# A change to a kernel

A Trainium2 kernel in Tile for eight cores. Each change is traced through the code before it is run; then its result is given, and at the end why.

## The inputs

From the reference program:

~~~python
kernel_name = 'mk_conv_attn_hybrid_d2_conv_nhwc768_r4_7e7bc7'
~~~

The reference program's inputs, by name, type and shape, before any split over the cores:

~~~text
x: bfloat16 [8, 32, 32, 192]
L0_conv_qkv_w: bfloat16 [192, 576]
L0_conv_qkv_b: bfloat16 [576]
L0_conv_proj_w: bfloat16 [192, 192]
L0_conv_proj_b: bfloat16 [192]
L0_conv_rel_pos_h: bfloat16 [63, 16]
L0_conv_rel_pos_w: bfloat16 [63, 16]
L1_attn_Wq: bfloat16 [192, 192]
L1_attn_bq: bfloat16 [192]
L1_attn_Wk: bfloat16 [192, 192]
L1_attn_bk: bfloat16 [192]
L1_attn_Wv: bfloat16 [192, 192]
L1_attn_bv: bfloat16 [192]
L1_ffn_W1: bfloat16 [16, 192, 192]
L1_ffn_b1: bfloat16 [16, 192]
L1_ffn_W2: bfloat16 [16, 192, 192]
L1_ffn_b2: bfloat16 [16, 192]
L1_ffn_Wg: bfloat16 [16, 192]
L1_ffn_bg: bfloat16 [16]
~~~

## The kernel

This version passes the check below. Parts that the changes do not touch are left out, as marked.

~~~python
import ml_dtypes
import numpy as np
from contextlib import ExitStack
import concourse.bass as bass
from concourse import mybir
from concourse.kernels.custom_comms.mesh import tile_mesh_allgather_device
BF = mybir.dt.bfloat16
F32 = mybir.dt.float32
U32 = mybir.dt.uint32
ACTF = mybir.ActivationFunctionType
OP = mybir.AluOpType
def input_shard_spec():
    return {"x": (("core_a", "core_b", "hbm"), None, None, None)}
def consts_np():
    c = {}
    c["ident"] = np.eye(128)
    oha = np.zeros((128, 8, 128))
    for kt in range(8):
        for q in range(128):
            m = (q % 4) * 4 + kt % 4
            for j in range(4):
                oha[32 * j + 16 + m, kt, q] = 1.0
# ... lines 23 to 52 left out
GROUP = [list(range(8))]
R_LO, R_HI = 1e-30, 1e25
def kernel(tc, ins, outs):
    nc = tc.nc
    V, S, G, T, SY = nc.vector, nc.scalar, nc.gpsimd, nc.tensor, nc.sync
# ... lines 58 to 60 left out
    with ExitStack() as es:
# ... lines 62 to 67 left out
        dp = es.enter_context(tc.tile_pool(name="dp", bufs=1, space=bass.MemoryType.DRAM))
        def sb(name, shape, dt=BF, tag=None):
            return big.tile(shape, dt, name=name, tag=tag or name)
        ph = {"on": True, "n": 0}
        def mtile(shape, dt, name):
            ph["n"] += 1
            if ph["on"] and ph["n"] % 3 == 0:
                return scp.tile(shape, dt, tag="m3", name=name)
            return mp.tile(shape, dt, tag="m", name=name)
        def m32(name="m"):
            return mtile([128, 512], F32, name)
        def m16(name="mb"):
            return mtile([128, 1024], BF, name)
        ses = es.enter_context(ExitStack())
        scp = ses.enter_context(tc.psum_pool(name="scp", bufs=1))
        mses = es.enter_context(ExitStack())
        mses.enter_context(tc.manual_schedule(engines={mybir.EngineType.PE}))
        xsb = sb("xsb", [128, 8, 192])
        xv = x[0].rearrange("h w c -> (h w) c").rearrange("(p t) c -> p t c", p=128)
        def const(name, shape):
            arr = cnp[name].astype(ml_dtypes.bfloat16)
            d = nc.inline_tensor(arr, name="c_" + name)
            t = cp.tile(shape, BF, name="k_" + name)
            return d, t
# ... lines 92 to 112 left out
        gmA = cp.tile([128, 192], F32, name="gmA")
        gmB = cp.tile([64, 192], F32, name="gmB")
# ... lines 115 to 121 left out
        eps5 = cp.tile([128, 1], F32, name="eps5")
        V.memset(eps5[:], 1e-5)
        wtmp = cp.tile([128, 1], F32, name="wtmp")
        S.preload_act_table_set("natural_log_exp_and_others")
        S.activation(wtmp[:], eps5[:], ACTF.Exp)
        ZZ = sb("ZZ", [128, 12288], tag="Z")
        ZA = ZZ[:, 0:8192].rearrange("p (a b c d e) -> p a b c d e", a=8, b=4, c=2, d=4)
        ZB = ZZ[:, 8192:12288].rearrange("p (a b c) -> p a b c", a=32, b=4)
        V.memset(ZZ[:, 8192:12288].bitcast(U32), 0)
        V.memset(ZZ[:, 0:4096].bitcast(U32), 0)
        def pad_alloc(name):
            pa = sb(name + "pA", [128, 3, 4, 32])
            pb = sb(name + "pB", [65, 3, 4, 32])
            G.memset(pa[:].rearrange("p g j c -> p (g j c)").bitcast(U32), 0)
            G.memset(pb[:].rearrange("p g j c -> p (g j c)").bitcast(U32), 0)
            return pa, pb
        def pad_fill(p, a, b, off):
            G.tensor_copy(p[0][:, :, :, 0:16], a[:, off:off + 192].rearrange("p (g j c) -> p g j c", g=3, j=4))
            G.tensor_copy(p[1][:, :, :, 0:16], b[:, off:off + 192].rearrange("p (g j c) -> p g j c", g=3, j=4))
# ... lines 141 to 143 left out
        mhalf = cp.tile([128, 8], F32, name="mhalf")
# ... lines 145 to 152 left out
        KV = sb("KV", [128, 6144], tag="X1")
# ... lines 154 to 161 left out
        ones1 = cp.tile([1, 128], BF, name="ones1")
        G.memset(ones1[:], 1.0)
        px = scp.tile([128, 1024], F32, tag="sc3", name="px")
# ... lines 165 to 170 left out
        def fill_rel():
            zc = sb("zc", [128, 2048], tag="X2")
            mh = scp.tile([128, 1024], F32, tag="sc2", name="mh")
# ... lines 174 to 191 left out
        stA = wk.tile([128, 2, 6], F32, tag="gst", name="gstA")
        stB = wk.tile([128, 2, 6], F32, tag="gst", name="gstB")
        gs = wk.tile([128, 4], F32, tag="gs", name="gs")
        for h in range(2):
            V.bn_stats(stA[:, h, :], xTA[:, h * 512:h * 512 + 512])
        mvA = wk.tile([128, 2], F32, tag="gmv", name="mvA")
# ... lines 198 to 200 left out
        mvB = wk.tile([128, 2], F32, tag="gmv", name="mvB")
# ... lines 202 to 206 left out
        gps = up.tile([128, 512], F32, tag="u", name="gps")
# ... lines 208 to 211 left out
        def norm_coef(n, ps, nm):
            g = wk.tile([128, 2], F32, tag="ngg", name="ngg" + nm)
            V.tensor_copy(g[0:n, :], ps)
            var = wk.tile([128, 1], F32, tag="ngv", name="ngv" + nm)
            V.scalar_tensor_tensor(var[0:n, :], g[0:n, 0:1], g[0:n, 0:1], g[0:n, 1:2], OP.mult, OP.subtract)
            lv = wk.tile([128, 1], F32, tag="ngl", name="ngl" + nm)
            S.activation(lv[0:n, :], var[0:n, :], ACTF.Ln, scale=-1.0, bias=eps5[0:n, :])
            rs = wk.tile([128, 1], F32, tag="ngr", name="ngr" + nm)
            S.activation(rs[0:n, :], lv[0:n, :], ACTF.Exp, scale=-0.5)
            nb = wk.tile([128, 1], F32, tag="ngb", name="ngb" + nm)
            V.scalar_tensor_tensor(nb[0:n, :], g[0:n, 0:1], -1.0, rs[0:n, :], OP.mult, OP.mult)
            return rs, nb
        wm = scp.tile([128, 1024], F32, tag="sc2", name="wm")
        def keep_warm(n, dst=None):
            d = wm if dst is None else dst
            for i in range(n):
                T.matmul(d[:, 0:512], lhsT=ident[:], rhs=w1A[:, 0:512], start=True, stop=True)
# ... lines 229 to 235 left out
        def q_alloc(nm):
            return [[[sb("%s%d%d%d" % (nm, v, a, b), [128, 3, 512], tag="Q%d%d" % (a, b + 2 * v)) for b in range(2)] for a in range(2)]
                    for v in range(2)]
        Qa = q_alloc("Qa")
        def proj_T(dst_ps, w, g, sA_, sB_, blk):
            c = slice(blk * 512, blk * 512 + 512)
            T.matmul(dst_ps, lhsT=w[0][:, g].rearrange("p j c -> p (j c)"), rhs=sA_[:, c], start=True, stop=False)
            T.matmul(dst_ps, lhsT=w[1][:, g].rearrange("p j c -> p (j c)"), rhs=sB_[:, c], start=False, stop=True)
        def k1(g, blk):
            c = slice(blk * 512, blk * 512 + 512)
            for v in range(2):
                ps = m32("k1ps")
                proj_T(ps[:], wk_[v], g, xnA, xnB, blk)
                V.tensor_tensor(Ka[v][:, g, c], ps[:], oh[v][:, c], OP.add)
        def q1_parts(g, blk, first=False):
# ... lines 251 to 253 left out
            def p0():
                ps = m32("q1ps")
                proj_T(ps[:], wq, g, xnA, xnB, blk)
                st["q"] = wk.tile([128, 512], BF, tag="qT", name="qT")
                ev(st["q"][:], ps[:])
# ... lines 259 to 275 left out
            def pb():
                qT = st["q"]
                rb = m32("rb")
                for qh in range(32):
                    rq = qT[:].rearrange("p (t q) -> p t q", t=4)[:, :, 4 * qh:4 * qh + 4]
                    ro = rb[:].rearrange("p (t q) -> p t q", t=4)[:, :, 4 * qh:4 * qh + 4]
                    T.matmul(ro, lhsT=ZB[:, qh].rearrange("p j m -> p (j m)"), rhs=rq, start=True, stop=True)
                st["w"] = wk.tile([128, 512], BF, tag="RW", name="RW")
                ev(st["w"][:], rb[:])
            return [p0, pb, lambda: pa(0), lambda: pa(1)]
        def vproj(dst, sA_, sB_, wvA, wvB, t0):
            ps = m32("vps")
            for u in range(2):
                c = slice((t0 + u) * 128, (t0 + u) * 128 + 128)
                o = ps[:, u * 192:u * 192 + 192]
                T.matmul(o, lhsT=sA_[:, c], rhs=wvA, start=True, stop=False)
                T.matmul(o, lhsT=sB_[:, c], rhs=wvB, start=False, stop=True)
            V.tensor_copy(dst[:, t0:t0 + 2, :, 0:16], ps[:, 0:384].rearrange("p (t h c) -> p t h c", t=2, h=12))
# ... lines 294 to 297 left out
        class Stream:
            def __init__(self):
                self.kind = {}
                self.cur = None
                self.pool = scp
                self.seq = [("sc2", 2, False), ("sc3", 2, True)]
                self.dense = False
                self.warm = (1, 0)
                self.hist = []
                self.ready = []
            def start(self, seq):
                self.flush()
                self.seq = seq
                self.warm = (2, 0)
            def bank(self, u):
                tag, w, _ = self.seq[0]
                if self.cur is None:
                    self.cur = self.pool.tile([128, w * 512], F32, tag=tag, name="sct")
                    self.pt = pp.tile([128, w * 512], BF, tag="P2", name="P")
                    self.units = []
                b = len(self.units)
                self.units.append((u, self.cur[:, b * 512:b * 512 + 512], self.pt[:, b * 512:b * 512 + 512]))
                if len(self.units) == w:
                    self.flush()
            def flush(self):
                if self.cur is None:
                    return
                w = len(self.units) * 512
                scores, scale, _ = self.kind[self.units[0][0][2]]
                if not self.seq[0][2]:
                    keep_warm(self.warm[1 if self.dense else 0], self.cur)
                scores(self.units)
                S.activation(self.pt[:, 0:w], self.cur[:, 0:w], ACTF.Exp, scale=scale)
                self.hist.append(self.units)
                self.cur = None
                end = self.seq[0][2]
                self.seq = self.seq[1:] + self.seq[:1]
                if end:
                    bgd.per += 1
                    u, bgd.urgent = bgd.urgent, []
                    self.emit_av(2)
                    for f in u:
                        f()
                    if bgd.two:
                        bgd.light(2)
                        bgd.dr += 1
                        self.dense = bgd.heavy(1 + bgd.dr % 2) > 0
                    else:
                        n = bgd.begin()
                        bgd.run(n)
                        self.dense = n > 0 and bgd.per % 2 == 0
            def emit_av(self, keep):
                while len(self.hist) > keep:
                    self.ready += self.hist.pop(0)
                while len(self.ready) >= 4 or (keep == 0 and self.ready):
                    k = self.ready[0][0][2]
                    b = [u for u in self.ready[:4] if u[0][2] == k]
                    self.kind[k][2](b)
                    self.ready = self.ready[len(b):]
            def drain(self):
                self.flush()
                self.emit_av(0)
                bgd.run_urgent()
        class Background:
            def __init__(self):
# ... lines 363 to 365 left out
                self.urgent = []
                self.two = False
                self.per = 0
                self.at = {}
                self.L, self.D = [], []
                self.dr = 0
                self.tail = False
                self.alt = False
                self.cur = None
            def ready(self, g):
                k, lag = g
                if k == "slot":
                    return len(free) > lag
                return k in self.at and self.per >= self.at[k] + lag
            def light(self, limit):
                n = 0
                for ch in self.L:
                    if n >= limit:
                        break
                    while ch and isinstance(ch[0], tuple) and self.ready(ch[0]):
                        ch.pop(0)
                    if ch and not isinstance(ch[0], tuple):
                        ch.pop(0)()
                        n += 1
                self.L = [c for c in self.L if c]
            def heavy(self, limit):
                n = 0
                while n < limit:
                    if self.cur is None:
                        c = [ch for ch in self.D if self.ready(ch[0])]
                        if not c:
                            return n
                        self.cur = c[0]
# ... lines 399 to 401 left out
                    n += 1
                    if not self.cur:
                        self.cur = None
                return n
            def run_urgent(self):
                u, self.urgent = self.urgent, []
                for f in u:
                    f()
            def add(self, fns, n):
                self.q += list(fns)
                self.rate = len(self.q) / float(max(n, 1))
            def begin(self):
                if not self.q:
                    self.credit = 0.0
                    return 0
                self.credit = min(self.credit + self.rate, 8.0)
                n = min(int(self.credit), 3)
                self.credit -= n
                return n
            def run(self, n):
                while self.q and n > 0:
                    if isinstance(self.q[0], tuple):
                        if self.q[0] not in done:
                            return
                        self.q.pop(0)
                        continue
                    self.q.pop(0)()
                    n -= 1
            def flush(self):
                self.run_urgent()
                while self.q:
                    f = self.q.pop(0)
                    if not isinstance(f, tuple):
                        f()
        free = [("X1", 0), ("X1", 1), ("X2", 0), ("X2", 1)]
        bgd = Background()
        rcall = sb("rcall", [128, 192], F32)
        def norm_o(g, n, U, O, rc, key):
            nt = n // 128
            ub = wk.tile([128, 512], BF, tag="ub", name="ub", bufs=6)
            V.tensor_copy(ub[:, 0:n], U[:, 0:n])
            def rest():
                tp = m16("utp")
                for tl in range(nt):
                    T.transpose(tp[:, tl * 128:(tl + 1) * 128], ub[:, tl * 128:(tl + 1) * 128], ident[:])
                tv = tp[:, 0:n].rearrange("p (t j c) -> p t j c", t=nt, j=4)
                r4 = rc.rearrange("p (t j o) -> p t j o", t=nt, j=4)
                V.reciprocal(r4, tv[:, :, :, 16:17])
                V.tensor_tensor(O[:, 0:nt, g * 64:(g + 1) * 64].rearrange("p t (j c) -> p t j c", j=4),
                                tv[:, :, :, 0:16], r4.to_broadcast([128, nt, 4, 16]), OP.mult)
                done.add(key)
                bgd.at[key] = bgd.per
            bgd.urgent.append(rest)
        FIRST = [(0, 0), (0, 1), (0, 2), (1, 0)]
        def make_av(kind, Va, blocks, Os, rc0):
            U = {}
            st = {"k": 0}
            def av(units):
                for i in range(max(len(u[0][1]) for u in units)):
                    for (u, _, p) in units:
                        j, segs, _k = u
                        if i >= len(segs):
                            continue
                        blk, g, kt = segs[i]
                        off, n = blocks[blk]
                        key = (blk, g)
                        shared = kind == 2 and key in FIRST
                        if key not in U:
                            if kind == 2:
                                if "t" not in st:
                                    st["t"] = up.tile([128, 512], F32, tag="u", name="U2")
                                h = st["k"] % 4
                                st["k"] += 1
                                U[key] = [st["t"][:, h * 128:h * 128 + 128], 0]
                            else:
                                U[key] = [up.tile([128, 512], F32, tag="u", name="U"), 0]
                        ent = U[key]
                        T.matmul(ent[0][32 * j:32 * j + 32, 0:n], lhsT=Va[:, kt, 4 * g + j, :], rhs=p[:, i * n:(i + 1) * n],
                                 start=(kt == 0 and (not shared or key == FIRST[0])), stop=(kt == 7 and (not shared or key == FIRST[-1])))
                        ent[1] += 1
                        if ent[1] == 32 and (not shared or key == FIRST[-1]):
                            for k2 in (FIRST if shared else [key]):
                                b2, gg = k2
                                c = rc0 + (blocks[b2][0] // 128) * 12 + gg * 4 * (n // 128)
                                norm_o(gg, n, U[k2][0], Os[b2], rcall[:, c:c + 4 * (n // 128)], (kind, b2, gg))
                                del U[k2]
            return av
        t1 = sb("t1", [128, 8, 192], F32)
        def layernorm(t, tts, dst):
            n = len(tts)
            mv = wk.tile([128, 4, 2], F32, tag="lmv", name="lmv")
            for i, tt in enumerate(tts):
                st = wk.tile([128, 6], F32, tag="lst", name="lst")
                V.bn_stats(st[:], t[:, tt, :])
                V.bn_aggr(mv[:, i, :], st[:])
            ve = wk.tile([128, 4], F32, tag="lve", name="lve")
            V.tensor_scalar(ve[:, 0:n], mv[:, 0:n, 1], 1e-5, None, OP.add)
            rs = wk.tile([128, 4], F32, tag="lrs", name="lrs")
            G.tensor_tensor(rs[:, 0:n], ve[:, 0:n], mhalf[:, 0:n], OP.pow)
            nb = wk.tile([128, 4], F32, tag="lnb", name="lnb")
            V.scalar_tensor_tensor(nb[:, 0:n], mv[:, 0:n, 0], -1.0, rs[:, 0:n], OP.mult, OP.mult)
            for i, tt in enumerate(tts):
                V.tensor_scalar(dst(i), t[:, tt, :], rs[:, i:i + 1], nb[:, i:i + 1], OP.mult, OP.add)
        def to_T(src, dA, dB, co, nt):
            tp = m16("ttp")
            n = nt * 128
            for tl in range(nt):
                T.transpose(tp[:, tl * 128:(tl + 1) * 128], src(tl)[:, 0:128], ident[:])
            for tl in range(nt):
                T.transpose(tp[0:64, 512 + tl * 128:512 + (tl + 1) * 128], src(tl)[:, 128:192], ident[:])
            c = slice(co, co + n)
            V.tensor_copy(dA[:, c], tp[:, 0:n])
            V.tensor_copy(dB[0:64, c], tp[0:64, 512:512 + n])
        W = {}
        tn = {}
        def post1_parts(blk, O):
            st = {}
            off, n = blocks1[blk]
            nt = n // 128
            t0 = off // 128
            def proj(tp):
                ps = m32("pjp")
                for u in range(2):
                    tl = tp * 2 + u
                    c = slice(tl * 128, tl * 128 + 128)
                    o = ps[:, u * 192:u * 192 + 192]
                    T.matmul(o, lhsT=oTA[:, c], rhs=W["pw"][0][:], start=True, stop=False)
                    T.matmul(o, lhsT=oTB[:, c], rhs=W["pw"][1][:], start=False, stop=True)
                tt = t0 + tp * 2
                V.tensor_tensor(t1[:, tt:tt + 2, :].rearrange("p a b -> p (a b)"), ps[:, 0:384],
                                xsb[:, tt:tt + 2, :].rearrange("p a b -> p (a b)"), OP.add)
            def ln():
                st["tn"] = wk.tile([128, 4, 192], BF, tag="tn", name="tn")
                layernorm(t1, [t0 + i for i in range(nt)], lambda i: st["tn"][:, i, :])
            def fin():
                if blk == 0:
                    tn["A"] = sb("tnA", [128, 1024], tag="xnA")
                    tn["B"] = sb("tnB", [65, 1024], tag="xnB")
                    G.memset(tn["B"][64:65, :], 1.0)
                to_T(lambda tl: st["tn"][:, tl, :], tn["A"], tn["B"], off, nt)
            return ([lambda: to_T(lambda tl: O[:, tl, :], oTA, oTB, 0, nt), lambda: None] + [lambda tp=tp: proj(tp) for tp in range(nt // 2)]
                    + [ln, lambda: None, lambda: None, fin, lambda: None])
        Q2, K2 = {}, {}
        def qk2_parts(blk):
            off, n = blocks1[blk]
            half = off // 512
            def one(g, which):
                if half not in Q2:
                    Q2[half] = sb("Q2_%d" % half, [128, 3, 512], tag="Q0%d" % (half * 2))
                    K2[half] = sb("K2_%d" % half, [128, 3, 512], tag="Q1%d" % (half * 2))
                w, d = (W["k2"], K2) if which == "k" else (W["q2"], Q2)
                ps = m32("qk2")
                c = slice(off, off + n)
                T.matmul(ps[:, 0:n], lhsT=w[0][:, g].rearrange("p j c -> p (j c)"), rhs=tn["A"][:, c], start=True, stop=False)
                T.matmul(ps[:, 0:n], lhsT=w[1][:, g].rearrange("p j c -> p (j c)"), rhs=tn["B"][:, c], start=False, stop=True)
                V.tensor_copy(d[half][:, g, off % 512:off % 512 + n], ps[:, 0:n])
            r = []
            for g in range(3):
                r.append(lambda g=g: one(g, "k"))
                r.append(lambda g=g: one(g, "q"))
                if g == 0:
                    for tp in range(n // 256):
                        r.append(lambda tp=tp: vproj(Va2, tn["A"], tn["B"], W["v2"][0][:], W["v2"][1][:], off // 128 + tp * 2))
            return r
        blocks1 = {0: (0, 512), 1: (512, 256), 2: (768, 256)}
        def scores1(units):
            for i in range(max(len(u[0][1]) for u in units)):
                for (u, o, _) in units:
                    j, segs, _k = u
                    if i >= len(segs):
                        continue
                    blk, g, kt = segs[i]
                    off, n = blocks1[blk]
                    r = slice(64 * (j // 2), 64 * (j // 2) + 64)
                    T.matmul(o[:, i * n:(i + 1) * n], lhsT=Ka[j % 2][r, g, kt * 128:kt * 128 + 128],
                             rhs=Qa[j % 2][kt // 4][off // 512][r, g, off % 512:off % 512 + n], start=True, stop=True)
        O1 = {b: sb("O1_%d" % b, [128, n // 128, 192]) for b, (_, n) in blocks1.items()}
        sm = Stream()
        sm.kind[1] = (scores1, 1.0, make_av(1, Va1, blocks1, O1, 0))
        k1(0, 0)
        keep_warm(3)
        for f in q1_parts(0, 0, True):
            f()
            keep_warm(3)
        def wload(name, wap, bap):
            a = sb(name + "A", [128, 192])
            b = sb(name + "B", [65, 192])
            SY.dma_start(out=a[:], in_=wap[0:128, :])
            SY.dma_start(out=b[0:64, :], in_=wap[128:192, :])
            SY.dma_start(out=b[64:65, :], in_=bap[:].unsqueeze(0))
            return a, b
        def load_w(n):
            if n[-1] == "1":
                ab = sb(n + "s", [128, 24, 192], tag="X2")
            else:
                ab = sb(n + "s", [128, 12288], tag="Z")[:, 0:4608].rearrange("p (a b) -> p a b", a=24)
            a, b = ab[:, 0:16, :], ab[:, 16:24, :]
            SY.dma_start(out=a, in_=ins[n][:, 0:128, :].rearrange("e h d -> h e d"))
            for hf in range(2):
                SY.dma_start(out=b[64 * hf:64 * hf + 64, :, :], in_=ins[n][8 * hf:8 * hf + 8, 128:192, :].rearrange("e h d -> h e d"))
            return a, b
        def loads2():
            W["pw"] = wload("pw", ins["L0_conv_proj_w"], ins["L0_conv_proj_b"])
            W["q2s"] = wload("q2", ins["L1_attn_Wq"], ins["L1_attn_bq"])
            W["k2s"] = wload("k2", ins["L1_attn_Wk"], ins["L1_attn_bk"])
            W["v2"] = wload("v2", ins["L1_attn_Wv"], ins["L1_attn_bv"])
            W["wg"] = sb("wgs", [16, 192])
            SY.dma_start(out=W["wg"][:], in_=ins["L1_ffn_Wg"][:, :])
            W["1s"] = load_w("L1_ffn_W1")
            for n in ("b1", "b2"):
                W[n] = sb(n + "s", [16, 192])
# ... lines 613 to 615 left out
            io_d = nc.inline_tensor(np.tile(np.arange(16, dtype=np.float32), (128, 1)), name="c_iota")
            W["iota"] = cp.tile([128, 16], F32, name="iota16")
            SY.dma_start(out=W["iota"][:], in_=io_d[:])
            W["q2"] = pad_alloc("wq2")
            W["k2"] = pad_alloc("wk2")
            pad_fill(W["q2"], W["q2s"][0], W["q2s"][1], 0)
            pad_fill(W["k2"], W["k2s"][0], W["k2s"][1], 0)
        loads2()
        xnd = [dp.tile([128, 1024], BF, name="xndA"), dp.tile([64, 1024], BF, name="xndB")]
# ... lines 625 to 627 left out
        W2p = sb("W2p", [128, 24, 192])
        def wt_parts(key, name, dst):
            def get():
                return W[key]
            def pA(i0):
                ps = m16("wtp")
                fa = get()[0].rearrange("p e d -> p (e d)")
                for u in range(4):
                    T.transpose(ps[:, u * 128:u * 128 + 128], fa[:, (i0 + u) * 128:(i0 + u + 1) * 128], ident[:])
                V.tensor_copy(dst[:, i0:i0 + 4, 0:128], ps[:, 0:512].rearrange("p (a b) -> p a b", a=4))
            def pB(i0):
                ps = m16("wtp")
                fb = get()[1].rearrange("p e d -> p (e d)")
                for u in range(4):
                    T.transpose(ps[:, u * 128:u * 128 + 128], fb[:, (i0 + u) * 128:(i0 + u + 1) * 128], ident[:])
                V.tensor_copy(dst[:].rearrange("p (hf i) c -> p i hf c", hf=2)[:, i0:i0 + 4, :, 128:192],
                              ps[:, 0:512].rearrange("p (i hf c) -> p i hf c", i=4, hf=2))
            return [lambda i0=i0: pA(i0) for i0 in range(0, 24, 4)] + [lambda i0=i0: pB(i0) for i0 in range(0, 12, 4)]
        wgA = sb("wgA", [128, 16])
        wgB = sb("wgB", [128, 16])
        def wg_trans():
            ps = m16("wgp")
            T.transpose(ps[:, 0:16], W["wg"][:, 0:128], ident[0:16, 0:16])
            T.transpose(ps[:, 16:32], W["wg"][:, 64:192], ident[0:16, 0:16])
            V.tensor_copy(wgA[:], ps[:, 0:16])
            V.tensor_copy(wgB[:], ps[:, 16:32])
        wvA, wvB = w1A[:, 384:576], w1B[:, 384:576]
        vp = [lambda t0=t0: vproj(Va1, xnA, xnB, wvA, wvB, t0) for t0 in (0, 2, 4, 6)]
        wt1 = wt_parts("1s", "L1_ffn_W1", W1p)
        wt2 = wt_parts("2s", "L1_ffn_W2", W2p)
        nop = lambda: None
        qa, qb = q1_parts(1, 0), q1_parts(2, 0)
        qc, qd, qe = q1_parts(0, 1), q1_parts(1, 1), q1_parts(2, 1)
        prep = {
            (0, 0): [vp[0], lambda: k1(0, 1), vp[1], qa[0], vp[2], qa[1], vp[3], qa[2], lambda: k1(1, 0), qa[3], lambda: k1(1, 1)],
            (0, 1): [qb[0], lambda: k1(2, 0), qb[1], qb[2], lambda: k1(2, 1), qb[3]],
            (0, 2): [qc[0], qd[0], qc[1], qc[2], qd[1], qc[3], qd[2], qd[3]],
        }
        late = [qe[0], nop] + qe[1:] + [(1, 0, 2)] + post1_parts(0, O1[0]) + qk2_parts(0) + [lambda: W.__setitem__("2s", load_w("L1_ffn_W2"))] + [(1, 1, 2)] + post1_parts(1, O1[1]) + qk2_parts(1)
        for blk in range(3):
            n = blocks1[blk][1]
            m = 512 // n
            if blk == 1:
                bgd.add(late, 22)
            for g in range(3):
                if blk == 0:
                    bgd.add(prep[(blk, g)], 7)
                for k0 in range(0, 8, m):
                    for j in (0, 2, 1, 3):
                        sm.bank((j, [(blk, g, kt) for kt in range(k0, k0 + m)], 1))
        blocks2 = {b: (128 * b, 128) for b in range(8)}
        def scores2(units):
            for i in range(max(len(u[0][1]) for u in units)):
                for (u, o, _) in units:
                    j, segs, _k = u
                    if i >= len(segs):
                        continue
                    blk, g, kt = segs[i]
                    off, n = blocks2[blk]
                    r = slice(32 * j, 32 * j + 32)
                    k4 = (kt % 4) * 128
                    T.matmul(o[:, i * n:(i + 1) * n], lhsT=K2[kt // 4][r, g, k4:k4 + 128],
                             rhs=Q2[off // 512][r, g, off % 512:off % 512 + n], start=True, stop=True)
        O2 = {b: sb("O2_%d" % b, [128, n // 128, 192]) for b, (_, n) in blocks2.items()}
        sm.kind[2] = (scores2, float(1.0 / np.sqrt(192.0)), make_av(2, Va2, blocks2, O2, 96))
        sm.flush()
        sm.flush()
        ses.close()
        ph["on"] = False
        ses = es.enter_context(ExitStack())
        scp = ses.enter_context(tc.psum_pool(name="scp2", bufs=1))
        sm.pool = scp
        moe_t = scp.tile([128, 512], F32, tag="moe", name="moe_t")
        sm.start([("sA", 2, False), ("sB", 2, True)])
        moe_ps = moe_t
        rh = sb("rh", [128, 16, 192], tag="KO")
        res, hpre = rh[:, 0:8, :], rh[:, 8:16, :]
        every = sb("every", [128, 8, 1536], tag="Z")
        hx = sb("hx", [128, 8, 256], tag="hx")
        W["sel"] = sb("sel", [16, 16, 128], tag="sel")
        sel_d = nc.inline_tensor(cnp["sel"].astype(ml_dtypes.bfloat16), name="c_sel")
        SY.dma_start(out=W["sel"][:].rearrange("a b c -> a (b c)"), in_=sel_d[:])
        xslot = {}
        mout = []
        gdone = set()
        def ffn(tt, last=False):
            st = {}
            def trans3(src):
                tp = m16("t3")
                for s, c0 in enumerate((0, 128, 64)):
                    T.transpose(tp[:, s * 128:(s + 1) * 128], src[:, c0:c0 + 128], ident[:])
                Sx = wk.tile([128, 3, 128], BF, tag="Sx", name="Sx", bufs=4)
                V.tensor_copy(Sx[:].rearrange("p a b -> p (a b)"), tp[:, 0:384])
                return Sx
            def mask_mult(tg):
                Sx, M = st["S"], st["M"]
                for x in ("X1", "X2"):
                    if x not in xslot:
                        xslot[x] = sb("mT" + x, [128, 2, 8, 3, 128], tag=x)
                st["slot"] = free.pop(0)
                mT = xslot[st["slot"][0]][:, st["slot"][1]]
                Mv = M[:].rearrange("p (m two) t -> p m two t", two=2)
                def mul(r, s, par):
                    k = r.stop - r.start
                    V.tensor_tensor(mT[r, :, s, :], Sx[r, s, :].unsqueeze(1).to_broadcast([k, 8, 128]), Mv[r, :, par, :], OP.mult)
                mul(slice(0, 128), 0, 0)
                mul(slice(0, 64), 1, 0)
                mul(slice(64, 128), 1, 1)
                mul(slice(0, 128), 2, 1)
                st["mT"] = mT
                if tt in mout:
                    mout.remove(tt)
            def moe(k0, k1_, Wp, bs):
                mT = st["mT"]
                if k0 == 0:
                    st["ps"] = moe_ps
                    if bgd.tail:
                        bgd.alt = not bgd.alt
                        if bgd.alt:
                            st["ps"] = up.tile([128, 512], F32, tag="u", name="moe_u")
                o = st["ps"][:, 0:192]
                for k in range(k0, k1_):
                    T.matmul(o, lhsT=mT[:, k // 3, k % 3, :], rhs=Wp[:, k, :], start=(k == 0), stop=False)
                if k1_ == 24:
                    free.append(st["slot"])
                    T.matmul(o, lhsT=st["maskT"][:], rhs=bs[:], start=False, stop=True)
            def load_M():
                M = wk.tile([128, 16, 128], BF, tag="M", name="M", bufs=3)
                d = st["md"]
                ts = d.tensor if hasattr(d, "tensor") else d
                SY.dma_start(out=M[:], in_=bass.AP(ts, d.offset, [[0, 128], [128, 16], [1, 128]]))
                st["M"] = M
                mout.append(tt)
                assert len(mout) <= 3
            def a0d():
                V.tensor_tensor(t1[:, tt, :], t1[:, tt, :], O2[tt][:, 0, :], OP.add)
                tx = wk.tile([128, 256], BF, tag="tnx", name="tnx")
                layernorm(t1, [tt], lambda i: tx[:, 0:192])
                V.tensor_copy(tx[:, 192:256], tx[:, 0:64])
                st["tx"] = tx
            def a0p():
                st["S"] = trans3(st["tx"])
            def a1a():
                Sx = st["S"]
                lp = m32("lg")
                o = lp[:, 0:16]
                T.matmul(o, lhsT=Sx[:, 0, :], rhs=wgA[:], start=True, stop=False)
                T.matmul(o, lhsT=Sx[64:128, 2, :], rhs=wgB[64:128, :], start=False, stop=False)
                T.matmul(o, lhsT=ones1[:], rhs=W["bg"][:], start=False, stop=True)
                lg = wk.tile([128, 16], F32, tag="lgs", name="lgs")
                V.tensor_copy(lg[:], o)
                mk = wk.tile([128, 16], BF, tag="mk", name="mk")
                mx = wk.tile([128, 8], F32, tag="mx", name="mx")
                ix = wk.tile([128, 8], U32, tag="ix", name="ix")
                V.max_with_indices(mx[:], ix[:], lg[:])
                xf = wk.tile([128, 1], F32, tag="xf", name="xf")
                V.tensor_copy(xf[:], ix[:, 0:1])
                V.tensor_scalar(mk[:], W["iota"][:], xf[:], None, OP.is_equal)
                st["mk"] = mk
            def a1b():
                mtp = m16("mtp")
                T.transpose(mtp[0:16, 0:128], st["mk"][:], ident[:])
                maskT = wk.tile([16, 128], BF, tag="maskT%d" % tt, name="maskT", bufs=1)
                V.tensor_copy(maskT[:], mtp[0:16, 0:128])
                st["maskT"] = maskT
                if last:
                    M = wk.tile([128, 16, 128], BF, tag="M", name="M", bufs=3)
                    for h in range(2):
                        mb = scp.tile([128, 1024], F32, tag=("sA", "sB")[h], name="mb")
                        for e in range(8):
                            T.matmul(mb[:, e * 128:(e + 1) * 128], lhsT=W["sel"][:, h * 8 + e, :], rhs=maskT[:], start=True, stop=True)
                        S.copy(M[:, h * 8:h * 8 + 8, :].rearrange("p e t -> p (e t)"), mb[:])
                    st["M"] = M
                else:
                    d = dp.tile([16, 128], BF, tag="md%d" % tt, name="md%d" % tt)
                    SY.dma_start(out=d[:], in_=maskT[:])
                    st["md"] = d[:]
                    load_M()
            def m1(k0):
                moe(k0, k0 + 6, W1p, W["b1"])
                if k0 == 18:
                    bgd.at[("h", tt)] = bgd.per
                    if last or bgd.tail:
                        gdone.add(tt)
                        bgd.at[("g", tt)] = bgd.per
                        S.activation(hx[:, tt, 0:192], st["ps"][:, 0:192], ACTF.Gelu)
                        S.activation(hx[:, tt, 192:256], st["ps"][:, 0:64], ACTF.Gelu)
                        st["dup"] = True
                    else:
                        V.tensor_copy(hpre[:, tt, :], st["ps"][:, 0:192])
            def b0():
                if "dup" not in st:
                    (V if bgd.tail else G).tensor_copy(hx[:, tt, 192:256], hx[:, tt, 0:64])
                st["S"] = trans3(hx[:, tt, :])
            def dense(f):
                f.dense = True
                return f
            def m2(k0):
                moe(k0, k0 + 6, W2p, W["b2"])
                if k0 == 18:
                    bgd.at[("r", tt)] = bgd.per
                    V.tensor_tensor(res[:, tt, :], st["ps"][:, 0:192], t1[:, tt, :], OP.add)
            return {"a0d": a0d, "a0p": a0p, "a1a": a1a, "a1b": a1b, "ld": (load_M if not last else nop),
                    "x1": lambda: mask_mult("X1"), "m1": [dense(lambda k0=k0: m1(k0)) for k0 in (0, 6, 12, 18)],
                    "b0": b0, "x2": lambda: mask_mult("X2"), "m2": [dense(lambda k0=k0: m2(k0)) for k0 in (0, 6, 12, 18)]}
        def gelu(t0, t1_):
            S.activation(hx[:, t0:t1_, 0:192], hpre[:, t0:t1_, :], ACTF.Gelu)
        ov = out[:, :, :, :].rearrange("r h w c -> r (h w c)").rearrange("r (p f) -> p r f", p=128)
        def gather(t0, t1_):
            c = slice(t0 * 192, t1_ * 192)
            tile_mesh_allgather_device(tc, every[:, :, c], res[:, t0:t1_, :].rearrange("p t c -> p (t c)"), "R p f -> S p R f",
                                       replica_groups=GROUP)
            SY.dma_start(out=ov[:, :, c], in_=every[:, :, c])
        def merge(*ls):
            r = []
            n = max(len(l) for l in ls)
            for i in range(n):
                for l in ls:
                    if i < len(l):
                        r.append(l[i])
            return r
        def banks(segs):
            for k0 in range(0, len(segs), 4):
                for j in range(4):
                    sm.bank((j, segs[k0:k0 + 4], 2))
        def pairs(first, k0, k1_):
            return [(b, g, kt) for (b, g) in first for kt in range(k0, k1_)]
        F = {t: ffn(t, t == 7) for t in range(8)}
        def mark(f, key):
            def g():
                f()
                bgd.at[key] = bgd.per
            return g
        bgd.add([(1, 2, 2)] + post1_parts(2, O1[2]) + qk2_parts(2), 6)
        banks(pairs(FIRST[:2], 0, 4) + pairs(FIRST[:2], 4, 6))
        banks(pairs(FIRST[2:], 0, 4) + pairs(FIRST[2:], 4, 6))
        bgd.flush()
        bgd.two = True
        sm.warm = (2, 0)
        keep_warm(8, m32("kw"))
        for k in ("go", ("h", -1), ("h", -2), ("r", -1), ("r", -2)):
            bgd.at[k] = bgd.per
        bgd.L.append([wg_trans])
        bgd.D.append([("go", 0)] + wt1)
        bgd.D.append([("go", 0)] + wt2)
        def gelus(c, n):
            for t in range(c, c + n):
                if t in gdone:
                    return
            gelu(c, c + n)
            if not bgd.tail:
                keep_warm(10, m32("kw"))
            for t in range(c, c + n):
                gdone.add(t)
                bgd.at[("g", t)] = bgd.per
        def chain_a(t):
            f = F[t]
            return [((2, t, 2), 0), mark(f["a0d"], ("a0", t)), (("a0", t), 2 if t < 7 else 1), f["a0p"], f["a1a"], mark(f["a1b"], ("m", t)),
                    (("m", t), 3 if t < 7 else 1), ("slot", 0), mark(f["x1"], ("x1", t))]
        def chain_c(t):
            f = F[t]
            return [(("h", t), 0), f["ld"], (("g", t), 2 if t < 4 else 1), f["b0"], ("slot", 0), mark(f["x2"], ("x2", t))]
        def chain_d(t):
            f = F[t]
            d = Chain([(("x1", t), 2)] + f["m1"]), Chain([(("x2", t), 2)] + f["m2"])
            d[0].rank, d[1].rank = (0, t), (1, t)
            return d
        banks(pairs(FIRST, 6, 8))
        for b in range(1, 8):
            t = b - 1
            bgd.L = [chain_a(t)] + bgd.L
            if t in (1, 3):
                bgd.L.append([(("h", t), 1), lambda t=t: gelus(t - 1, 2)])
            bgd.L.append(chain_c(t))
            d1, d2 = chain_d(t)
            bgd.D.append(d1)
            bgd.D.append(d2)
            for g in range(1 if b == 1 else 0, 3):
                banks(pairs([(b, g)], 0, 8))
        sm.drain()
        def flag_sum():
            V.tensor_reduce(bsum[:], badall[:].rearrange("p r f -> p (r f)"), mybir.AxisListType.X, OP.add)
            V.tensor_copy(bsumb[:], bsum[:])
            ps = m32("fl")
            T.matmul(ps[0:1, 0:1], lhsT=bsumb[:], rhs=onesc[:], start=True, stop=True)
            V.tensor_copy(flag[:], ps[0:1, 0:1])
        bgd.tail = True
        F[7]["a0d"]()
        bgd.at[("a0", 7)] = bgd.per
        ok = wk.tile([128, 192], F32, tag="ok", name="ok", bufs=1)
        gsum = wk.tile([128, 1], F32, tag="gsum", name="gsum", bufs=1)
        bad = wk.tile([128, 16], BF, tag="bad", name="bad", bufs=1)
        V.tensor_scalar(ok[:], rcall[:], R_LO, None, OP.is_gt)
        V.scalar_tensor_tensor(ok[:], rcall[:], R_HI, ok[:], OP.is_lt, OP.mult, accum_out=gsum[:])
        V.tensor_scalar(bad[:], gsum[:].to_broadcast([128, 16]), 192.0, None, OP.not_equal)
        badall = wk.tile([128, 8, 16], BF, tag="badall", name="badall", bufs=1)
        tile_mesh_allgather_device(tc, badall[:], bad[:], "R p f -> S p R f", replica_groups=GROUP)
        bsum = wk.tile([128, 1], F32, tag="bsum", name="bsum", bufs=1)
        bsumb = wk.tile([128, 1], BF, tag="bsumb", name="bsumb", bufs=1)
        flag = wk.tile([1, 1], mybir.dt.int32, tag="flag", name="flag", bufs=1)
        onesc = cp.tile([128, 1], BF, name="onesc")
        V.memset(onesc[:], 1.0)
        bgd.L = [chain_a(7)[2:]] + bgd.L
        for t in range(4, 7):
            bgd.L.append([(("h", t), 0), lambda t=t: gelus(t, 1)])
        bgd.L.append(chain_c(7)[2:])
        d1, d2 = chain_d(7)
        bgd.D = sorted(bgd.D + [d1, d2], key=lambda c: c.rank)
        gs_ = [(0, 4), (4, 6)]
        n = 0
        while bgd.L or bgd.D or bgd.cur:
            bgd.per += 1
            n += 1
            assert n < 200
            bgd.light(3)
            bgd.heavy(2 if ("m", 7) in bgd.at and ("x1", 7) not in bgd.at else 1)
            if gs_ and all(("r", t) in bgd.at for t in range(*gs_[0])):
                gather(*gs_.pop(0))
        for g in gs_:
            gather(*g)
        flag_sum()
        gather(6, 8)
        ses.close()
        mses.close()
        fr = nc.values_load(flag[0:1, 0:1])
        with tc.If(fr > 0), ExitStack() as fes:
            scp = fes.enter_context(tc.psum_pool(name="scp3", bufs=1))
            xnA = sb("xnA3", [128, 1024], tag="xnA")
            xnB = sb("xnB3", [65, 1024], tag="xnB")
# ... lines 957 to 963 left out
            ZZ = sb("ZZ3", [128, 12288], tag="Z")
            ZA = ZZ[:, 0:8192].rearrange("p (a b c d e) -> p a b c d e", a=8, b=4, c=2, d=4)
            ZB = ZZ[:, 8192:12288].rearrange("p (a b c) -> p a b c", a=32, b=4)
            V.memset(ZZ[:].bitcast(U32), 0)
            KV = sb("KV3", [128, 6144], tag="X1")
# ... lines 969 to 980 left out
            def exact(head, tt, score, scale, Va, dst):
                ps = scp.tile([128, 1024], F32, tag="sc2", name="xs")
                for a in range(2):
                    score(ps[:, a * 512:a * 512 + 512], head // 4, slice(32 * (head % 4), 32 * (head % 4) + 32), tt, a)
                mx = wk.tile([128, 1], F32, tag="xmx", name="xmx")
                V.tensor_reduce(mx[:], ps[:], mybir.AxisListType.X, OP.max)
                nm = wk.tile([128, 1], F32, tag="xnm", name="xnm")
                V.tensor_scalar(nm[:], mx[:], -scale, None, OP.mult)
                P = pp.tile([128, 1024], BF, tag="P2", name="xP")
                S.activation(P[:], ps[:], ACTF.Exp, scale=scale, bias=nm[:])
                tp = m16("xtp")
                for kt in range(8):
                    T.transpose(tp[:, kt * 128:kt * 128 + 128], P[:, kt * 128:kt * 128 + 128], ident[:])
                PT = pp.tile([128, 1024], BF, tag="P2", name="xPT")
                V.tensor_copy(PT[:], tp[:])
                o = up.tile([128, 512], F32, tag="u", name="xo")
                for kt in range(8):
                    T.matmul(o[:, 0:32], lhsT=PT[:, kt * 128:kt * 128 + 128], rhs=Va[:, kt, head, :], start=(kt == 0), stop=(kt == 7))
                rc = wk.tile([128, 1], F32, tag="xrc", name="xrc")
                V.reciprocal(rc[:], o[:, 16:17])
                V.tensor_scalar(dst, o[:, 0:16], rc[:], None, OP.mult)
            def xs1(o, g, r, tt, a):
                c = (tt % 4) * 128
                j = r.start // 32
                rr = slice(64 * (j // 2), 64 * (j // 2) + 64)
                T.matmul(o, lhsT=Qa[j % 2][a][tt // 4][rr, g, c:c + 128], rhs=Ka[j % 2][rr, g, a * 512:a * 512 + 512], start=True, stop=True)
            def xs2(o, g, r, tt, a):
                c = (tt % 4) * 128
                T.matmul(o, lhsT=Q2[tt // 4][r, g, c:c + 128], rhs=K2[a][r, g, :], start=True, stop=True)
            for tt in range(8):
                blk = 0 if tt < 4 else 1 + (tt - 4) // 2
                for h in range(12):
                    exact(h, tt, xs1, 1.0, Va1, O1[blk][:, tt - blocks1[blk][0] // 128, h * 16:h * 16 + 16])
            Q2.clear()
            K2.clear()
            for blk in range(3):
                for f in post1_parts(blk, O1[blk]) + qk2_parts(blk):
                    f()
            for tt in range(8):
                for h in range(12):
                    exact(h, tt, xs2, float(1.0 / np.sqrt(192.0)), Va2, O2[tt][:, 0, h * 16:h * 16 + 16])
            moe_ps = scp.tile([128, 512], F32, tag="moe", name="moe3")
            rh = sb("rh3", [128, 16, 192], tag="KO")
            res, hpre = rh[:, 0:8, :], rh[:, 8:16, :]
            every = sb("every3", [128, 8, 1536], tag="Z")
            hx = sb("hx3", [128, 8, 256], tag="hx")
            xslot.clear()
            bgd.tail = False
            for tt in range(8):
                f = ffn(tt)
                for k in ("a0d", "a0p", "a1a", "a1b", "x1"):
                    f[k]()
                for m in f["m1"]:
# ... lines 1034 to 1041 left out
~~~

## The check

Each version is built for the chip and then run in the instruction-level simulator with its race detector on. The run must end, and the outputs must be finite and agree with the reference within bounds. A version can fail by a data race, a semaphore race, a deadlock, NaN or inf, wrong values, a read of memory that it has not written, or a refusal by the build. The simulator fills memory that was never written with NaN and refuses most reads of bytes that still belong to an earlier tile. Tile gives a tile its slot at its first write; tiles of one tag take their slots in the order in which the code first writes them, while other ready work may be reordered; a deadlock over slots is found when the kernel is built.

## Change 1, to the kernel above

~~~diff
--- before.py
+++ after.py
@@ -452,7 +452,7 @@
                 done.add(key)
                 bgd.at[key] = bgd.per
             bgd.urgent.append(rest)
-        FIRST = [(0, 0), (0, 1), (0, 2), (1, 0)]
+        FIRST = [[(0, 0), (0, 1), (0, 2), (1, 0)], [(1, 1), (1, 2), (2, 0), (2, 1)]]
         def make_av(kind, Va, blocks, Os, rc0):
             U = {}
             st = {"k": 0}
@@ -465,9 +465,15 @@
                         blk, g, kt = segs[i]
                         off, n = blocks[blk]
                         key = (blk, g)
-                        shared = kind == 2 and key in FIRST
+                        sh = [l for l in FIRST if key in l] if kind == 2 else []
+                        sh = sh[0] if sh else None
                         if key not in U:
-                            if kind == 2:
+                            if sh is FIRST[1]:
+                                if "t2" not in st:
+                                    st["t2"] = scp.tile([128, 512], F32, tag="m3", name="U3")
+                                h = sh.index(key)
+                                U[key] = [st["t2"][:, h * 128:h * 128 + 128], 0]
+                            elif kind == 2:
                                 if "t" not in st:
                                     st["t"] = up.tile([128, 512], F32, tag="u", name="U2")
                                 h = st["k"] % 4
@@ -477,10 +483,12 @@
                                 U[key] = [up.tile([128, 512], F32, tag="u", name="U"), 0]
                         ent = U[key]
                         T.matmul(ent[0][32 * j:32 * j + 32, 0:n], lhsT=Va[:, kt, 4 * g + j, :], rhs=p[:, i * n:(i + 1) * n],
-                                 start=(kt == 0 and (not shared or key == FIRST[0])), stop=(kt == 7 and (not shared or key == FIRST[-1])))
+                                 start=(kt == 0 and (not sh or key == sh[0])), stop=(kt == 7 and (not sh or key == sh[-1])))
                         ent[1] += 1
-                        if ent[1] == 32 and (not shared or key == FIRST[-1]):
-                            for k2 in (FIRST if shared else [key]):
+                        if ent[1] == 32 and (not sh or key == sh[-1]):
+                            if sh is FIRST[1]:
+                                bgd.at["U3"] = bgd.per
+                            for k2 in (sh or [key]):
                                 b2, gg = k2
                                 c = rc0 + (blocks[b2][0] // 128) * 12 + gg * 4 * (n // 128)
                                 norm_o(gg, n, U[k2][0], Os[b2], rcall[:, c:c + 4 * (n // 128)], (kind, b2, gg))
@@ -663,7 +671,7 @@
             (0, 1): [qb[0], lambda: k1(2, 0), qb[1], qb[2], lambda: k1(2, 1), qb[3]],
             (0, 2): [qc[0], qd[0], qc[1], qc[2], qd[1], qc[3], qd[2], qd[3]],
         }
-        late = [qe[0], nop] + qe[1:] + [(1, 0, 2)] + post1_parts(0, O1[0]) + qk2_parts(0) + [lambda: W.__setitem__("2s", load_w("L1_ffn_W2"))] + [(1, 1, 2)] + post1_parts(1, O1[1]) + qk2_parts(1)
+        late = [qe[0], nop] + qe[1:] + [(1, 0, 2)] + post1_parts(0, O1[0]) + qk2_parts(0) + [lambda: W.__setitem__("2s", load_w("L1_ffn_W2"))] + [(1, 1, 2)] + post1_parts(1, O1[1]) + qk2_parts(1) + [wg_trans] + wt1
         for blk in range(3):
             n = blocks1[blk][1]
             m = 512 // n
@@ -692,14 +700,8 @@
         sm.kind[2] = (scores2, float(1.0 / np.sqrt(192.0)), make_av(2, Va2, blocks2, O2, 96))
         sm.flush()
         sm.flush()
-        ses.close()
         ph["on"] = False
-        ses = es.enter_context(ExitStack())
-        scp = ses.enter_context(tc.psum_pool(name="scp2", bufs=1))
-        sm.pool = scp
-        moe_t = scp.tile([128, 512], F32, tag="moe", name="moe_t")
-        sm.start([("sA", 2, False), ("sB", 2, True)])
-        moe_ps = moe_t
+        sm.start([("sc2", 2, False), ("sc3", 2, True)])
         rh = sb("rh", [128, 16, 192], tag="KO")
         res, hpre = rh[:, 0:8, :], rh[:, 8:16, :]
         every = sb("every", [128, 8, 1536], tag="Z")
@@ -709,6 +711,11 @@
         SY.dma_start(out=W["sel"][:].rearrange("a b c -> a (b c)"), in_=sel_d[:])
         xslot = {}
         mout = []
+        mbank = {}
+        def get_moe():
+            if "t" not in mbank:
+                mbank["t"] = scp.tile([128, 512], F32, tag="m3", name="moe_t")
+            return mbank["t"]
         gdone = set()
         def ffn(tt, last=False):
             st = {}
@@ -740,7 +747,7 @@
             def moe(k0, k1_, Wp, bs):
                 mT = st["mT"]
                 if k0 == 0:
-                    st["ps"] = moe_ps
+                    st["ps"] = get_moe()
                     if bgd.tail:
                         bgd.alt = not bgd.alt
                         if bgd.alt:
@@ -793,7 +800,7 @@
                 if last:
                     M = wk.tile([128, 16, 128], BF, tag="M", name="M", bufs=3)
                     for h in range(2):
-                        mb = scp.tile([128, 1024], F32, tag=("sA", "sB")[h], name="mb")
+                        mb = scp.tile([128, 1024], F32, tag=("sc2", "sc3")[h], name="mb")
                         for e in range(8):
                             T.matmul(mb[:, e * 128:(e + 1) * 128], lhsT=W["sel"][:, h * 8 + e, :], rhs=maskT[:], start=True, stop=True)
                         S.copy(M[:, h * 8:h * 8 + 8, :].rearrange("p e t -> p (e t)"), mb[:])
@@ -858,18 +865,14 @@
                 f()
                 bgd.at[key] = bgd.per
             return g
-        bgd.add([(1, 2, 2)] + post1_parts(2, O1[2]) + qk2_parts(2), 6)
-        banks(pairs(FIRST[:2], 0, 4) + pairs(FIRST[:2], 4, 6))
-        banks(pairs(FIRST[2:], 0, 4) + pairs(FIRST[2:], 4, 6))
+        bgd.add(merge([(1, 2, 2)] + post1_parts(2, O1[2]) + qk2_parts(2), [nop, nop, nop, nop] + wt2), 11)
+        for l in FIRST:
+            banks(pairs(l, 0, 6))
         bgd.flush()
         bgd.two = True
         sm.warm = (2, 0)
-        keep_warm(8, m32("kw"))
         for k in ("go", ("h", -1), ("h", -2), ("r", -1), ("r", -2)):
             bgd.at[k] = bgd.per
-        bgd.L.append([wg_trans])
-        bgd.D.append([("go", 0)] + wt1)
-        bgd.D.append([("go", 0)] + wt2)
         def gelus(c, n):
             for t in range(c, c + n):
                 if t in gdone:
@@ -883,7 +886,7 @@
         def chain_a(t):
             f = F[t]
             return [((2, t, 2), 0), mark(f["a0d"], ("a0", t)), (("a0", t), 2 if t < 7 else 1), f["a0p"], f["a1a"], mark(f["a1b"], ("m", t)),
-                    (("m", t), 3 if t < 7 else 1), ("slot", 0), mark(f["x1"], ("x1", t))]
+                    (("m", t), 3 if t < 7 else 1), ("slot", 0), ("U3", 0), mark(f["x1"], ("x1", t))]
         def chain_c(t):
             f = F[t]
             return [(("h", t), 0), f["ld"], (("g", t), 2 if t < 4 else 1), f["b0"], ("slot", 0), mark(f["x2"], ("x2", t))]
@@ -892,7 +895,8 @@
             d = Chain([(("x1", t), 2)] + f["m1"]), Chain([(("x2", t), 2)] + f["m2"])
             d[0].rank, d[1].rank = (0, t), (1, t)
             return d
-        banks(pairs(FIRST, 6, 8))
+        for l in FIRST:
+            banks(pairs(l, 6, 8))
         for b in range(1, 8):
             t = b - 1
             bgd.L = [chain_a(t)] + bgd.L
@@ -902,8 +906,9 @@
             d1, d2 = chain_d(t)
             bgd.D.append(d1)
             bgd.D.append(d2)
-            for g in range(1 if b == 1 else 0, 3):
-                banks(pairs([(b, g)], 0, 8))
+            for g in range(3):
+                if (b, g) not in FIRST[0] + FIRST[1]:
+                    banks(pairs([(b, g)], 0, 8))
         sm.drain()
         def flag_sum():
             V.tensor_reduce(bsum[:], badall[:].rearrange("p r f -> p (r f)"), mybir.AxisListType.X, OP.add)
@@ -1019,7 +1024,7 @@
             for tt in range(8):
                 for h in range(12):
                     exact(h, tt, xs2, float(1.0 / np.sqrt(192.0)), Va2, O2[tt][:, 0, h * 16:h * 16 + 16])
-            moe_ps = scp.tile([128, 512], F32, tag="moe", name="moe3")
+            mbank.clear()
             rh = sb("rh3", [128, 16, 192], tag="KO")
             res, hpre = rh[:, 0:8, :], rh[:, 8:16, :]
             every = sb("every3", [128, 8, 1536], tag="Z")
~~~

### Trace

1. Hunks in order.
   - `FIRST` becomes two lists of four keys.
   - `av` gives `FIRST[1]` a bank "U3" in scp tag "m3"; start/stop follow `sh`, and `bgd.at["U3"]` is set.
   - `late` gains `wg_trans` and `wt1`.
   - scp stays open; the score tags are sc2/sc3.
   - `get_moe` takes its tile from "m3" lazily; the last mask uses sc2/sc3.
   - The last `bgd.add` merges in `wt2`; the warm-up and the L/D entries for wg/wt go.
   - `chain_a` gains ("U3", 0).
   - The kt 6..7 passes and the key loop skip all eight keys.
   - The fallback clears `mbank`.

2. Does the shared U3 bank accumulate correctly? `pairs(l, 0, 6)` yields 24 segs, so the first group is (1,1) kt 0..3 for j 0..3. `start=(kt == 0 and (not sh or key == sh[0]))` fires once per quadrant j, before the other three keys touch their columns. The Trainium skill's PSUM page says that such a start clears the bank's bits on that quadrant and that later matmuls without it overwrite clear elements, then add. (1,2), (2,0) and (2,1) use disjoint 128-column slices, so their sums hold. U2 is another bank, and no unshared key starts there until `FIRST[0]` is finished.

3. Who else uses "m3"? `ph["on"] = False` precedes the first U3 write, so `mtile` no longer picks it. `moe_t` is first written in m1, after x1, which waits on ("U3", 0). `bgd.at["U3"]` is set in the same call that emits the four `V.tensor_copy(ub...)` reads of the bank. The order U3, then moe_t is therefore the code order.

4. Are wt1, wt2 and wg_trans emitted before use? `late` was 40 entries and is now 50, at 50/22 per period. The 15 entries after (1, 1, 2) start around period 14 of 24 and need about seven periods, so K2/Q2 for kt 0..5 exist before the kind-2 scores. Whatever remains goes out at `bgd.flush()`, before `bgd.two = True`. `merge` is defined above its call. (1,2,2) finishes in the second of twelve periods, so the flush skips no pending condition. W1p's allocation is left out and is not guessed at.

5. Now the two-queue phase. Per period, `flush` emits av for the previous period, runs the urgent list, then `light(2)`, then `heavy(1 + dr % 2)`. Four units make a period. Let p = 1 be the first after `bgd.two = True`. FIRST[0] kt 6..7 takes p1-p2 and FIRST[1] takes p3-p4. b = 1 now adds no banks, because (1,0), (1,1) and (1,2) are all in FIRST. b = 2 adds only (2,2), p5-p6; b = 3 is p7-p12; b = 4 starts at p13.

6. Completion keys. The last av of FIRST[0] is at p3 and its `rest` at p4, so at[(2,0,2)] = 4. FIRST[1] ends at p5 and rests at p6: at[(2,1,2)] = 6. (2,2) ends at p7 and rests at p8: at[(2,2,2)] = 8. U3 is set at p5, before light runs there, so its gate never holds anything. Token tiles 0, 1 and 2 thus become ready almost together.

7. Question: does tile 0 still finish ahead of tile 1? `bgd.L = [chain_a(t)] + bgd.L` puts later tiles in front, and light runs at most two functions, one per chain. By hand, with A0, A1, A2 the chains:
   - p5: A0 a0d. p6: A1 a0d. p7: A0 a0p (lag 2 from 5).
   - p8: A2 a0d, A1 a0p; limit reached, A0 gets nothing.
   - p9: A1 a1a, A0 a1a.
   - p10: A2 a0p, A1 a1b (m1 = 10); limit reached, A0 gets nothing.
   - p11: A2 a1a, A0 a1b (m0 = 11). p12: A2 a1b (m2 = 12).
   - p13: A1's lag 3 is met, x1 for tile 1 at 13. p14: x1 for tile 0 at 14.

   `mout` reaches 3 at p12, so `assert len(mout) <= 3` holds, and four slots were free. Tile 1 has overtaken tile 0.

8. Consequence in `heavy`. `chain_d` waits (("x1", t), 2): tile 1 is ready at p15, tile 0 only at p16. At p15 `c = [ch for ch in self.D if self.ready(ch[0])]` holds only tile 1's m1 chain, which becomes `cur`. With two parts at odd p and one at even p, its four parts fall at p15, p15, p16, p17, giving at[("h", 1)] = 17. Tile 0's m1 starts at p17 and continues with p18, p19, p19, so its `V.tensor_copy(hpre[:, tt, :], ...)` comes at p19. The three left-out lines in `heavy` follow the choice of chain, and the printed `self.cur = c[0]` already fixes tile 1. The opposite parity also gives h1 = 17 with tile 0 unfinished.

9. Who relies on the old order? `if t in (1, 3): bgd.L.append([(("h", t), 1), lambda t=t: gelus(t - 1, 2)])` waits only on ("h", 1), lag 1, so it is ready at p18. In that light A3 uses at most one of two calls, C0 waits on ("h", 0), and the gelus entry is next. `gelus(0, 2)` finds neither tile in `gdone` and issues `S.activation(hx[:, 0:2, 0:192], hpre[:, 0:2, :], ACTF.Gelu)`. `hpre[:, 0, :]` has no write before it in the code; the write comes at p19. Even a light delayed to p19 precedes that period's heavy.

10. Could Tile order this read behind the later write? The dependency is taken from code order, so the later copy becomes a write after the read. `hpre` is `rh[:, 8:16, :]`, tag "KO", whose only writes so far are tile 1's row. Row 0 of this half has no contents of its own: its bytes are unwritten or an earlier KO tile's. The check refuses that read.

11. Remaining places. The last-mask tiles in sc2/sc3 come after `sm.drain()`. `mbank.clear()` makes `get_moe` take a new tile from the fallback's own scp. For `ub`, four copies at p3, four at p5 and one at p7 fit six buffers, as the rests run at p4 and p6. Those places close.

12. Weighing: bank sharing, "m3" hand-over and early transposes hold. The certain fault is the reordering of tiles 0 and 1, fixed when the code is emitted and so present on every schedule: Gelu for tiles 0 and 1 reads `hpre[:, 0, :]` before anything writes it. The forecast is a refused read of unwritten or stale bytes.

Verdict before the run: it reads memory that it has not written, or goes out of bounds (chance of passing: 4 in 100).

### Result

The version read memory that it had not written, or went out of bounds.

~~~text
concourse.bass_interp.WorkerFailure: Worker process crashed during simulation: 1 (exit code 1), 2 (exit code 1), 3 (exit code 1), 4 (exit code 1), 5 (exit code 1), 6 (exit code 1), 7 (exit code 1), 8 (exit code 1)
Worker 1 raised RuntimeError: Attempt to read data for sbuf tensor rh_2163 (id: 233) accessed memory that's potentially conflicting with
- KO_179 (line 70, id: 30)
~~~

## Trying a fix

Steps 9 and 10 found it: worker 1's `rh_2163` (id 233) is read by `gelus(0, 2)` in row 0 of `hpre`, bytes still held by `KO_179` (line 70, id 30). The pair entry has to wait for both tiles; one added gate serves tiles 2 and 3 too.

~~~diff
--- before.py
+++ after.py
@@ -902,5 +902,5 @@
             bgd.L = [chain_a(t)] + bgd.L
             if t in (1, 3):
-                bgd.L.append([(("h", t), 1), lambda t=t: gelus(t - 1, 2)])
+                bgd.L.append([(("h", t - 1), 1), (("h", t), 1), lambda t=t: gelus(t - 1, 2)])
             bgd.L.append(chain_c(t))
             d1, d2 = chain_d(t)
~~~

With both gates, `gelus(0, 2)` moves from p18 to p21, after h1 = 17 and h0 = 19; the second pair runs at p27. Recounted through p36, `mout` peaks at 3, at most three `Sx` tiles wait, and slots keep returning, so neither assert nor gate should stick. Remaining risks are slot waits over tags in left-out lines and a race or wrong value that the early stop hid. Chance of passing: 77 in 100.

The patched version passed the check.

The run confirms the added gate: the refused read is gone, no second fault showed, and the result holds for the simulator only, since the patched version was not run on a chip. The patch cures the fault. It gives up the earlier Gelu at p18, which could not be right. The `t in (1, 3)` entry covers both pairs; the tail's `gelus(t, 1)` needs no mending. The period counts and the `mout` peak were recounted, not printed by the run.

## Why change 1 failed

The deciding rule is the check's refusal of bytes that belong to an earlier tile. Before the change, tile 1 followed tile 0 by two groups of its own, (1, 1) and (1, 2), four periods, which kept the single gate true. A chip would be harmed too: by the code, `hx` row 0 gets Gelu of stale bytes and no later call on the main path redoes it (not run).

The trace in hindsight. Steps 7 to 9 decided it: the light queue by hand, then the heavy order, then the gate that names only tile 1; their periods hold on a recount. Step 1 is false where it says that the kt 6..7 passes skip all eight keys: those passes visit all eight, and only the loop over `b` skips them, as step 5 has it.

Step 8 rested partly on three left-out lines of `heavy`; step 4 left W1p's allocation open. The result settles step 10's alternative: the bytes belonged to an earlier KO tile. The patched version keeps the shared U3 bank and the "m3" hand-over, so those doubts close in the simulator.

To carry over. When a change moves the periods at which work becomes ready in an emission queue, replay the queue by hand and check that each consumer of several tiles is gated on every one of them, or on one that the code still makes last, and not merely on the tile that used to finish last.
